# A change to a kernel

A Trainium2 kernel in raw Bass. Each change is traced through the code before it is run; then its result is given, and at the end why.

## The inputs

The reference program's inputs, by name, type and shape:

~~~text
L0_attn_x: float32 [16, 256, 128]
L0_attn_W_kv: float32 [128, 32]
L0_attn_g_kv: float32 [32]
L0_attn_W_kdec: float32 [32, 128]
L0_attn_W_vdec: float32 [32, 128]
L0_attn_W_q: float32 [128, 64]
L0_attn_W_qdec: float32 [64, 128]
L0_attn_W_krope: float32 [128, 512]
L0_attn_W_qrope: float32 [64, 512]
L0_attn_W_o: float32 [128, 128]
L0_ffn_router_w: float32 [128, 8]
L0_ffn_router_b: float32 [8]
L0_ffn_routed_w1: float32 [8, 128, 64]
L0_ffn_routed_w3: float32 [8, 128, 64]
L0_ffn_routed_w2: float32 [8, 64, 128]
L0_ffn_shared_w1: float32 [2, 128, 64]
L0_ffn_shared_w3: float32 [2, 128, 64]
L0_ffn_shared_w2: float32 [2, 64, 128]
L1_attn_Wq: float32 [128, 128]
L1_attn_Wk: float32 [128, 128]
L1_attn_Wv: float32 [128, 128]
L1_attn_Wo: float32 [128, 128]
L1_attn_rel_emb: float32 [32, 16]
L1_ffn_gate_w: float32 [8, 128]
L1_ffn_gate_b: float32 [8]
L1_ffn_w1: float32 [8, 512, 128]
L1_ffn_b1: float32 [8, 512]
L1_ffn_w2: float32 [8, 128, 512]
L1_ffn_b2: float32 [8, 128]
L2_attn_Wq: float32 [128, 256]
L2_attn_Wk: float32 [128, 256]
L2_attn_Wv: float32 [128, 256]
L2_attn_Wo: float32 [256, 128]
L2_ffn_gamma_light: float32 [128]
L2_ffn_wq_light: float32 [128, 512]
L2_ffn_wkv_light: float32 [128, 1024]
L2_ffn_wo_light: float32 [512, 128]
L2_ffn_q_routing_token: float32 [128]
L2_ffn_kv_routing_token: float32 [128]
L2_ffn_gamma_heavy: float32 [128]
L2_ffn_wq_heavy: float32 [128, 512]
L2_ffn_wkv_heavy: float32 [1024, 128]
L2_ffn_wo_heavy: float32 [512, 128]
L3_attn_Wqkv_w: float32 [3072, 128]
L3_attn_Wqkv_b: float32 [3072]
L3_attn_Wo_w: float32 [128, 1024]
L3_attn_Wo_b: float32 [128]
L3_attn_ghost: float32 [16]
L3_ffn_index_b: int32 [256]
L3_ffn_index_t: int32 [256]
L3_ffn_sw1: float32 [64, 128]
L3_ffn_sb1: float32 [64]
L3_ffn_sw2: float32 [64, 128]
L3_ffn_sb2: float32 [64]
L3_ffn_sw3: float32 [128, 64]
L3_ffn_sb3: float32 [128]
L3_ffn_s_ln_g: float32 [64]
L3_ffn_s_ln_b: float32 [64]
L3_ffn_sg_w: float32 [1, 128]
L3_ffn_sg_b: float32 [1]
L3_ffn_eg_w: float32 [8, 128]
L3_ffn_eg_b: float32 [8]
L3_ffn_exp_bias: float32 [8]
L3_ffn_ew1: float32 [8, 64, 128]
L3_ffn_eb1: float32 [8, 64]
L3_ffn_ew2: float32 [8, 64, 128]
L3_ffn_eb2: float32 [8, 64]
L3_ffn_ew3: float32 [8, 128, 64]
L3_ffn_eb3: float32 [8, 128]
L3_ffn_sel_ln_g: float32 [64]
L3_ffn_sel_ln_b: float32 [64]
~~~

## The kernel

This version passes the check below. Parts that the changes do not touch are left out, as marked.

~~~python
import math
from contextlib import ExitStack
import numpy as np
import concourse.bass as bass
from concourse import mybir
ALU = mybir.AluOpType
ACT = mybir.ActivationFunctionType
AX = mybir.AxisListType
F32 = mybir.dt.float32
U32 = mybir.dt.uint32
P = 128
BATCH, SEQ, DM = 16, 256, 128
TILES = BATCH * SEQ // P
TOK = BATCH * SEQ
BIG = 1.0e30
LN_EPS = 1e-5
CREDIT = 1
BANK = 512
# ... lines 19 to 54 left out
    before = np.concatenate([(c < q), (c < q + P)], 1).astype(np.float32)
# ... lines 56 to 78 left out
class Core:
    def __init__(self, nc, ctx, dram):
        self.nc, self.dram = nc, dram
        self.at, table, _ = shape_constants()
        self.X = ctx.enter_context(nc.sbuf_tensor("X", [P, TILES, DM], F32))
        self.XT = ctx.enter_context(nc.sbuf_tensor("XT", [P, (BATCH + 1) * SEQ], F32))
        self.cst = ctx.enter_context(nc.sbuf_tensor("cst", [P, table.shape[1]], F32))
        self.mv = ctx.enter_context(nc.sbuf_tensor("mv", [P, TILES, 2], F32))
        self.rstd = ctx.enter_context(nc.sbuf_tensor("rstd", [P, TILES], F32))
        self.W = [ctx.enter_context(nc.sbuf_tensor(f"W{i}", [P, W_COLS[i]], F32)) for i in range(2)]
        self.bank = [ctx.enter_context(nc.psum_tensor(f"bank{i}", [P, BANK], F32)) for i in range(8)]
# ... lines 90 to 129 left out
def load_weights(core, eng, k):
    for name, rows, cols in WEIGHTS[k]:
        src = core.dram[name]
        if src.shape[0] == 1 and rows > 1:
            src = src.to_broadcast([rows, cols])
# ... lines 135 to 142 left out
def give_credit(sp, credited):
    for s in credited:
        sp.sem_inc(s, 1)
def counter(start):
    total = [start]
    def one_more():
        total[0] += 1
        return total[0]
    return one_more
def carry_waits(core, eng):
    eng.sem_inc(core.carried, 1)
def loaded_count(k):
    return 16 * len(WEIGHTS[k])
# ... lines 156 to 201 stand in the diff
                dve.tensor_scalar(core.rstd[:, :], core.rstd[:, :], 1.0 / DM, None, ALU.mult).then_inc(var_ready, 1)
                dve.wait_ge(std_ready, 1 + CREDIT)
                dve.tensor_scalar(std[:, :], std[:, :], 1e-12 / math.sqrt(DM), None, ALU.max).then_inc(var_ready, 1)
                dve.wait_ge(var_ready, 2 + CREDIT)
                dve.reciprocal(core.rstd[:, :], std[:, :]).then_inc(rstd_ready, 1)
                dve.wait_ge(rstd_ready, 1 + CREDIT)
            else:
                dve.tensor_scalar(core.rstd[:, :], core.mv[:, :, 1], LN_EPS, None, ALU.add).then_inc(var_ready, 1)
# ... lines 210 to 261 stand in the diff
        self.hpc = P // D
        self.chunks = -(-H // self.hpc)
# ... lines 264 to 267 left out
        self.units = [(qt, h, BANK // keys[qt][1]) for qt in range(2)
                      for h in range(0, H, BANK // keys[qt][1])]
        self.two_banks = self.slots > 4
    def rows(self, c):
        return min(self.hpc, self.H - c * self.hpc) * self.D
def attention_stage(core, ctx, n, hd, steps, epilogue, setup=None, moments=True,
                    next_weights=(), head_bias=False, ghost=None, weights_of=None):
    nc, X, XT = core.nc, core.X, core.XT
# ... lines 276 to 282 stand in the diff
    sem = lambda s: new_sem(core, ctx, f"a{n}_{s}", credited)
    mem = ExitStack()
    sb = lambda s, shape, dt=F32: mem.enter_context(nc.sbuf_tensor(f"a{n}_{s}", shape, dt))
    with mem:
        mem.callback(retire, core, credited)
        S0, S1, T0, T1, O0, O1, PRE, EPI = core.bank
        sbank, tbank, obank = [S0, S1], [T0, T1], [O0, O1]
        B = {}
        B["xs"] = sb("xs", [P, SEQ])
        B["q"] = [sb(f"q{i}", [P, hd.chunks, SEQ]) for i in range(2)]
        B["k"] = sb("k", [P, hd.chunks, SEQ])
# ... lines 294 to 302 stand in the diff
        rx = sb("rx", [P, H, dvp])
        rt = sb("rt", [P, slots, P])
        on = sb("on", [P, slots, P])
        B["bias"] = sb("bias", [P, H, SEQ]) if head_bias else None
        S = {}
        for s in ("x_copied", "step_mm", "step_out", "k_spread", "k_out", "scores", "masked", "probs", "turned", "turned_out0",
                  "turned_out1", "values", "recip", "repeated", "rep_turned", "rep_out", "normed", "projected",
                  "residual", "stats", "aggregated", "v_zero", "ghosted",
                  "rope_added", "epilogue", "moments_kept"):
            S[s] = sem(s)
        steps.alloc(sb, sem, B, S)
        B["stat"] = sb("stat", [P, 6])
        B["mv"] = sb("mv", [P, 2])
# ... lines 316 to 318 left out
        ident = core.const("ident")
# ... lines 320 to 324 left out
        EW = 2 if hd.two_banks else 1
        block = mem.enter_context(nc.Block())
        at_slot = [[] for _ in range(U)]
        for j in range(NS):
            at_slot[min(U - 1, 1 + j * (U - 1) // NS)].append(j)
        def unit_runs(u):
            qt, h0, nh = units[u]
            h = h0
            while h < h0 + nh:
                c = h // hd.hpc
# ... lines 335 to 340 stand in the diff
            for k in next_weights:
                load_weights(core, sp, k)
        @block.tensor
# ... lines 344 to 354 stand in the diff
                    if steps.roped:
                        pe.wait_ge(S["rope_added"], (2 * i + b + 1) * NR + CREDIT)
                for h, m, c in unit_runs(u):
                    rows = hd.rows(c)
                    mm = pe.matmul(sbank[s % 2][:, (h - h0) * kw:(h - h0 + m) * kw],
                                   B["q"][b][0:rows, c, qt * P:(qt + 1) * P],
# ... lines 361 to 381 stand in the diff
                    ob = obank[slot // 4] if hd.two_banks else obank[qt]
# ... lines 383 to 389 stand in the diff
                for r in range(EW):
                    ne = (4 * i + e) * EW + r
                    if r == 0:
                        pe.wait_ge(S["repeated"], 4 * i + e + 1 + CREDIT)
                        pe.wait_ge(S["residual"], 4 * i + e + CREDIT)
                    pe.wait_ge(S["rep_out"], ne + CREDIT)
# ... lines 396 to 400 left out
            def epi_project(i, e):
                pe.wait_ge(S["normed"], 4 * i + e + 1 + CREDIT)
                wo = epilogue.wo
                for j in range(slots):
                    mm = pe.matmul(EPI[:, 0:DM], on[:, j, :], wo[:, j * DM:(j + 1) * DM],
                                   start=(j == 0), stop=(j == slots - 1))
                mm.then_inc(S["projected"], 1)
            def step(i, b, j):
                seq = 2 * i + b
                pe.wait_ge(S["step_out"], seq * NS + j + CREDIT)
                if j == 0:
                    pe.wait_ge(S["x_copied"], seq + 1 + CREDIT)
# ... lines 413 to 453 stand in the diff
                    dve.tensor_reduce(top[:, qt, h0:h0 + nh],
                                      sbank[s % 2][:, :].rearrange("p (h k) -> p h k", k=kw), AX.X, ALU.min
# ... lines 456 to 467 stand in the diff
                    dve.reciprocal(rden[:, qt, :], rden[:, qt, :]).then_inc(S["recip"], 1)
                else:
# ... lines 470 to 476 stand in the diff
                    for r in range(2):
                        ins = dve.tensor_tensor(on[:, 4 * r:4 * r + 4, :].rearrange("p a b -> p (a b)"),
                                                obank[r][:, :], rt[:, 4 * r:4 * r + 4, :].rearrange("p a b -> p (a b)"),
                                                ALU.mult)
                else:
                    ins = dve.tensor_tensor(on[:, :, :].rearrange("p a b -> p (a b)"), obank[qt][:, :],
                                            rt[:, :, :].rearrange("p a b -> p (a b)"), ALU.mult)
                ins.then_inc(S["normed"], 1)
            def residual(i, e):
                t = 4 * i + e
# ... lines 487 to 508 stand in the diff
                        dve.wait_ge(S["rope_added"], seq * NR + max(steps.rank(j) - 1, 0) + CREDIT)
                    steps.dve(dve, core, B, S, PRE, j, b % 2, seq).then_inc(S["step_out"], 1)
# ... lines 511 to 555 stand in the diff
                    if r == 0:
                        act.wait_ge(S["normed"], 4 * i + e + CREDIT)
                    act.activation(rt[:, 4 * r:4 * r + 4, :].rearrange("p a b -> p (a b)"), EPI[:, :],
                                   ACT.Copy).then_inc(S["rep_out"], 1)
            def step(i, b, j):
                seq = 2 * i + b
                if steps.engine[j] == "act":
                    act.wait_ge(S["step_mm"], seq * NS + j + 1 + CREDIT)
                    if steps.kinds[j] == "k":
                        act.wait_ge(S["k_spread"], seq * NK + CREDIT)
# ... lines 566 to 584 stand in the diff
                seq = 2 * i + b
                pool.wait_ge(S["step_mm"], seq * NS + CREDIT)
                carry_waits(core, pool)
                steps.copy_x(pool, core, B, S, seq)
                pool.tensor_copy(B["xs"][:, :], XT[:, bass.ds(seq * SEQ, SEQ)]).then_inc(S["x_copied"], 1)
            def step(i, b, j):
# ... lines 591 to 604 left out
                if kind == "k":
# ... lines 606 to 609 left out
                    for c in range(c0, c1):
                        a, z, rows = c * hd.hpc, min(H, (c + 1) * hd.hpc), hd.rows(c)
                        ins = pool.tensor_tensor(
# ... lines 613 to 615 left out
                    ins.then_inc(S["k_spread"], 1)
            def repeat(i, e):
                pool.wait_ge(S["recip"], 4 * i + e + 1 + CREDIT)
                pool.wait_ge(S["rep_turned"], (4 * i + e) * EW + CREDIT)
                carry_waits(core, pool)
                pool.tensor_copy(rx[:, :, :], rden[:, e % 2, :].unsqueeze(2).to_broadcast([P, H, dvp])
                                 ).then_inc(S["repeated"], 1)
# ... lines 623 to 639 stand in the diff
    roped = False
    def alloc(self, sb, sem, B, S):
# ... lines 642 to 645 left out
    def copy_x(self, pool, core, B, S, seq):
        pass
# ... lines 648 to 681 left out
        dve.tensor_tensor(xt, y, xt, ALU.add).then_inc(S["residual"], 1)
def bias_setup_stage(core, ctx, bias):
    nc = core.nc
    credited = []
    sem = lambda s: new_sem(core, ctx, f"bias_{s}", credited)
# ... lines 687 to 689 left out
    with ExitStack() as mem:
        mem.callback(retire, core, credited)
        rows = mem.enter_context(nc.sbuf_tensor("bias_rows_sb", [16, 383], F32))
        block = mem.enter_context(nc.Block())
# ... lines 694 to 705 left out
        def _(dve):
            dve.wait_ge(rows_mm, 1 + CREDIT)
            dve.scalar_tensor_tensor(rows[:, :], core.bank[2][0:16, 0:383], -1.0, core.const("future", 16),
                                     ALU.mult, ALU.add).then_inc(rows_out, 1)
        @block.sync
        def _(sp):
            give_credit(sp, credited)
            sp.wait_ge(rows_out, 1 + CREDIT)
            sp.dma_start(scratch, rows[:, :]).then_inc(rows_stored, 16)
            sp.wait_ge(rows_stored, 16 + CREDIT)
            window = bass.AP(scratch.tensor, 0, [[1, P], [383, 16], [1, SEQ]])
            sp.dma_start(bias, window).then_inc(bias_in, 16)
        @block.scalar
        def _(act):
            for g in range(8):
                act.wait_ge(flip_mm, g + 1 + CREDIT)
                act.activation(bias[:, 2 * g:2 * g + 2, :].rearrange("p h c -> p (h c)"), core.bank[g % 2][:, :],
                               ACT.Copy).then_inc(flip_out, 1)
def l1_attention(core, ctx, next_weights=()):
    hd = Heads(16, 8, 8, [(0, P), (0, SEQ)], causal=True)
    attention_stage(core, ctx, 2, hd, RotarySteps(2), Epilogue(weight(core, 2, "l1_wo")),
                    next_weights=next_weights, head_bias=True)
class PlainSteps(Steps):
# ... lines 729 to 744 left out
    def pe(self, pe, core, B, S, PRE, j, b, seq):
# ... lines 746 to 760 left out
        t, part = divmod(r, per)
        return pe.matmul(PRE[:, :], B["xs"][:, t * P:(t + 1) * P], w[:, part * BANK:(part + 1) * BANK],
                         start=True, stop=True)
    def act(self, act, core, B, S, PRE, j, b, seq):
# ... lines 765 to 771 left out
        for c in range(c0, c1):
            bias = B["nbq"][:, c:c + 1] if q else weight(core, self.stage, self.biases[1])[:, c:c + 1]
            ins = act.activation(dst[:, c, :], PRE[:, (c - c0) * SEQ:(c - c0 + 1) * SEQ], ACT.Identity,
                                 bias=bias, scale=self.scale if q else 1.0)
        return ins
    def dve(self, dve, core, B, S, PRE, j, b, seq):
# ... lines 778 to 782 left out
        t, part = divmod(r, per)
# ... lines 784 to 791 left out
def l2_attention(core, ctx, next_weights=()):
    hd = Heads(16, 16, 16, [(0, P), (0, SEQ)], causal=True)
# ... lines 794 to 804 left out
def l3_attention(core, ctx, next_weights=()):
    hd = Heads(16, 64, 64, [(0, P), (0, SEQ)], causal=True)
# ... lines 807 to 822 left out
    def copy_x(self, pool, core, B, S, seq):
        pool.tensor_tensor(B["kvs"][:, :, :], self.KV[:, bass.ds(seq * 2, 2), :],
                           self.rkv[:, bass.ds(seq * 2, 2)].unsqueeze(2).to_broadcast([P, 2, 32]),
                           ALU.mult).then_inc(S["kv_scaled"], 1)
# ... lines 827 to 860 left out
def latent_stage(core, ctx, KV, rkv):
    nc = core.nc
    credited = []
    sem = lambda s: new_sem(core, ctx, f"kv_{s}", credited)
    x_copied, kv_mm, kv_out, squared, mean_ready, std_ready, rkv_ready, pad_zero = (
        sem("x_copied"), sem("mm"), sem("out"), sem("squared"), sem("mean"), sem("std"), sem("rkv"), sem("pad_zero"))
    with ExitStack() as mem:
        mem.callback(retire, core, credited)
        xs = [mem.enter_context(nc.sbuf_tensor(f"kv_xs{i}", [P, SEQ], F32)) for i in range(2)]
        sq = mem.enter_context(nc.sbuf_tensor("kv_sq", [P, 2, 32], F32))
        std = mem.enter_context(nc.sbuf_tensor("kv_std", [P, TILES], F32))
        block = mem.enter_context(nc.Block())
        @block.sync
        def _(sp):
            give_credit(sp, credited)
        @block.gpsimd
        def _(pool):
            pool.memset(KV[:, TILES:TILES + 2, :], 0.0).then_inc(pad_zero, 1)
            pool.memset(rkv[:, TILES:TILES + 2], 0.0).then_inc(pad_zero, 1)
            with pool.Fori(0, BATCH // 2) as i:
                for b in range(2):
                    pool.wait_ge(kv_mm, 2 * i + CREDIT)
                    carry_waits(core, pool)
                    pool.tensor_copy(xs[b][:, :], core.XT[:, bass.ds((2 * i + b) * SEQ, SEQ)]).then_inc(x_copied, 1)
# ... lines 885 to 913 left out
        def _(act):
            act.wait_ge(mean_ready, BATCH + 1 + CREDIT)
            act.activation(std[:, :], rkv[:, 0:TILES], ACT.Sqrt).then_inc(std_ready, 1)
def l0_attention(core, ctx, next_weights=()):
# ... lines 918 to 921 left out
        hd = Heads(16, 40, 8, [(0, P), (0, SEQ)], causal=True)
# ... lines 923 to 926 left out
def gate_stage(core, ctx, n, w, m, dve_part, act_part, outs, setup=None):
    nc = core.nc
    credited = []
    sem = lambda s: new_sem(core, ctx, f"g{n}_{s}", credited)
    logits_mm, logits_out, logits_turned, dve_done, act_done, ready, turned, turned_out, extra = [
        sem(s) for s in ("logits_mm", "logits_out", "logits_turned", "dve_done", "act_done", "ready", "turned",
                         "turned_out", "extra")]
# ... lines 934 to 936 left out
        LT = mem.enter_context(nc.sbuf_tensor(f"g{n}_LT", [m, TOK], F32))
        sb = lambda s, shape, dt=F32: mem.enter_context(nc.sbuf_tensor(f"g{n}_{s}", shape, dt))
        B = {"logits": core.bank[0][:, 0:TILES * m].rearrange("p (t e) -> p t e", e=m), "sb": sb}
        if setup:
            setup(B)
        ident = core.const("ident")
        block = mem.enter_context(nc.Block())
        @block.sync
        def _(sp):
            give_credit(sp, credited)
# ... lines 947 to 969 left out
        def _(dve):
            dve.wait_ge(core.weights_in[n], loaded_count(n))
            dve.wait_ge(logits_turned, 1 + CREDIT)
            dve_done_so_far = counter(CREDIT)
            dve_part(dve, core, B, dve_done, dve_done_so_far, act_done, ready, extra)
# ... lines 975 to 988 left out
        ins = dve.max(B["vals"][:, t, :], scores[:, t, :])
# ... lines 990 to 992 left out
        ins = dve.max_index(B["idx"][:, t, :], B["vals"][:, t, :], scores[:, t, :])
# ... lines 994 to 998 left out
    stats, aggregated, kept = sems
# ... lines 1000 to 1006 left out
    dve.tensor_copy(joined(core.mv[:, bass.ds(t, 1), :]), B["mv"][:, :]).then_inc(kept, 1)
# ... lines 1008 to 1043 left out
def l0_ffn(core, ctx, next_weights=()):
    nc, X, XT = core.nc, core.X, core.XT
    credited = []
    sem = lambda s: new_sem(core, ctx, f"f0_{s}", credited)
    with ExitStack() as mem:
        mem.callback(retire, core, credited)
        sb = lambda s, shape, dt=F32: mem.enter_context(nc.sbuf_tensor(f"f0_{s}", shape, dt))
# ... lines 1051 to 1055 left out
        B = {"stat": sb("stat", [P, 6]), "mv": sb("mv", [P, 2])}
        up, silu_out, product, hidden, down, residual, stats, aggregated, kept = [
            sem(s) for s in ("up", "silu_out", "product", "hidden", "down", "residual", "stats", "aggregated", "kept")]
        w = lambda s: weight(core, 1, s)
        ident = core.const("ident")
        gate_rows = core.const("gaterows", 8)
        PAIRS = 5
        bank = core.bank
        block = mem.enter_context(nc.Block())
        @block.sync
        def _(sp):
            give_credit(sp, credited)
            for k in next_weights:
                load_weights(core, sp, k)
# ... lines 1070 to 1098 left out
        def _(act):
            with act.Fori(0, 4) as i:
                for u in range(2 * PAIRS):
                    act.wait_ge(up, i * 10 + u + 1 + CREDIT)
                    act.wait_ge(hidden, i * 10 + max(u - 1, 0) + CREDIT)
                    act.activation(act_sb[u % 2][:, :], bank[3 * (u % 2)][:, :], ACT.Silu).then_inc(silu_out, 1)
# ... lines 1105 to 1170 left out
def l1_ffn(core, ctx, next_weights=()):
    nc, X, XT = core.nc, core.X, core.XT
    credited = []
    sem = lambda s: new_sem(core, ctx, f"f1_{s}", credited)
    with ExitStack() as mem:
        mem.callback(retire, core, credited)
        sb = lambda s, shape, dt=F32: mem.enter_context(nc.sbuf_tensor(f"f1_{s}", shape, dt))
# ... lines 1178 to 1184 left out
        B = {"stat": sb("stat", [P, 6]), "mv": sb("mv", [P, 2])}
# ... lines 1186 to 1190 left out
        ident = core.const("ident")
        bank = core.bank
        GB, HB, YB, BB = bank[0:2], bank[2:4], bank[4:8], None
        block = mem.enter_context(nc.Block())
        @block.sync
        def _(sp):
            give_credit(sp, credited)
            for k in next_weights:
                load_weights(core, sp, k)
        @block.gpsimd
        def _(pool):
            with pool.Fori(0, 4) as i:
                for g in range(2):
                    pool.wait_ge(bias_mm, i * 8 + CREDIT)
                    carry_waits(core, pool)
                    pool.tensor_copy(winS[g][:, :], winT[:, bass.ds((2 * i + g) * BANK, BANK)]
                                     ).then_inc(win_copied, 1)
# ... lines 1208 to 1247 left out
        def _(act):
            with act.Fori(0, 4) as i:
                for g in range(2):
                    for c in range(4):
                        act.wait_ge(up, (2 * i + g) * 4 + c + 1 + CREDIT)
                        act.wait_ge(down, i * 8 + CREDIT)
                        act.activation(hid[g][:, c, :], HB[c % 2][:, :], ACT.Relu).then_inc(hidden, 1)
# ... lines 1255 to 1290 left out
    credited = []
    sem = lambda s: new_sem(core, ctx, f"sel_{s}", credited)
# ... lines 1293 to 1295 left out
        sb = lambda s, shape, dt=F32: mem.enter_context(nc.sbuf_tensor(f"sel_{s}", shape, dt))
# ... lines 1297 to 1299 left out
        block = mem.enter_context(nc.Block())
        @block.sync
        def _(sp):
            give_credit(sp, credited)
            for k, name in enumerate(("l3_ib", "l3_it")):
                sp.dma_start(raw[:, k, 0:SELT], core.dram[name + "col"]).then_inc(loaded, 16)
                sp.dma_start(raw[:, k, SELT:C], core.dram[name + "row"].to_broadcast([P, NSEL])).then_inc(loaded, 16)
# ... lines 1307 to 1323 left out
def l3_ffn(core, ctx, next_weights=()):
    nc, X, XT = core.nc, core.X, core.XT
    HF = 64
    GR = TOK // BANK
    NZ = TILES + 8 * SELT
    w = lambda s: weight(core, 7, s)
    ident, bank = core.const("ident"), core.bank
    with ExitStack() as outer:
        osb = lambda s, shape, dt=F32: outer.enter_context(nc.sbuf_tensor(f"f3_{s}", shape, dt))
        M = {"jcol": osb("jcol", [P, SELT]), "jrow": osb("jrow", [P, NSEL])}
        U = osb("U", [P, NZ, HF])
        YS = osb("YS", [P, SELT, P + 1])
        jshift = osb("jshift", [P, SELT, GR])
        selected_stage(core, ctx, M)
        credited = []
        sem = lambda s: new_sem(core, ctx, f"f3a_{s}", credited)
# ... lines 1340 to 1368 left out
            def _(sp):
                give_credit(sp, credited)
            @block.gpsimd
            def _(pool):
                with pool.Fori(0, GR // 2) as i:
                    for g in range(2):
                        pool.wait_ge(up, 2 * i + CREDIT)
                        carry_waits(core, pool)
                        pool.tensor_copy(xs[g][:, :], XT[:, bass.ds((2 * i + g) * BANK, BANK)]).then_inc(x_copied, 1)
# ... lines 1378 to 1562 left out
        credited = []
# ... lines 1564 to 1571 left out
            B = {"stat": sb("stat", [P, 6]), "mv": sb("mv", [P, 2])}
# ... lines 1573 to 1580 left out
            def _(sp):
                give_credit(sp, credited)
# ... lines 1583 to 1622 left out
            def _(act):
                with act.Fori(0, GR // 2) as i:
                    for g in range(2):
                        G = 2 * i + g
                        act.wait_ge(turned, G + 1 + CREDIT)
                        act.wait_ge(out_mm, 2 * i + CREDIT)
                        act.activation(zT[g][:, :], ZB[g][0:HF, :], ACT.Copy).then_inc(turned_out, 1)
# ... lines 1630 to 1665 left out
    nc, XT = core.nc, core.XT
    R = 2 * BATCH
    credited = []
    sem = lambda s: new_sem(core, ctx, f"r_{s}", credited)
    with ExitStack() as mem:
        mem.callback(retire, core, credited)
        sb = lambda s, shape, dt=F32: mem.enter_context(nc.sbuf_tensor(f"r_{s}", shape, dt))
        s, t, junk, sc, u, sel = [sb(n, [R, SEQ]) for n in ("s", "t", "junk", "sc", "u", "sel")]
        smax, na, m, S, L = [sb(n, [R, 1]) for n in ("smax", "na", "m", "S", "L")]
# ... lines 1675 to 1682 left out
        logk, before, ident = core.const("logk", R), core.const("before"), core.const("ident")
        bank = core.bank
        block = mem.enter_context(nc.Block())
        @block.sync
        def _(sp):
            give_credit(sp, credited)
# ... lines 1689 to 1709 left out
        def _(pool):
            pool.wait_ge(exped, 1 + CREDIT)
            with pool.Fori(0, BATCH // 2) as i:
                for b in range(2):
                    pool.wait_ge(spread, 2 * i + CREDIT)
                    pool.tensor_tensor(row[b][:, :], sc[:, :],
                                       ident[0:R, bass.ds(2 * i + b, 1)].to_broadcast([R, SEQ]),
                                       ALU.mult).then_inc(row_ready, 1)
# ... lines 1718 to 1804 left out
def l2_ffn(core, ctx, next_weights=()):
# ... lines 1806 to 1819 left out
        core = Core(nc, ctx, dram)
        normalize_stage(core, ctx, 0, first=True, next_weights=(0, 1))
        l0_attention(core, ctx)
        normalize_stage(core, ctx, 1, next_weights=(2,))
        l0_ffn(core, ctx)
        normalize_stage(core, ctx, 2, next_weights=(3,))
        l1_attention(core, ctx)
        normalize_stage(core, ctx, 3, next_weights=(4,))
        l1_ffn(core, ctx)
        normalize_stage(core, ctx, 4, next_weights=(5,))
        l2_attention(core, ctx)
        normalize_stage(core, ctx, 5, next_weights=(6,))
        l2_ffn(core, ctx)
        normalize_stage(core, ctx, 6, next_weights=(7,))
# ... lines 1834 to 1836 left out
        normalize_stage(core, ctx, 8, last=True)
# ... lines 1838 to 1927 left out
    given, dram = {}, {}
# ... lines 1929 to 1931 left out
        dram[name] = nc.dram_tensor("in_" + name, a.shape, mybir.dt.from_np(a.dtype), kind="ExternalInput").ap()
# ... lines 1933 to 1936 left out
~~~

## The check

Each version is built for the chip and then run in the instruction-level simulator with its race detector on. The run must end, and the outputs must be finite and agree with the reference within bounds. A version can fail by a data race, a semaphore race, a deadlock, NaN or inf, wrong values, a read of memory that it has not written, or a refusal by the build. The simulator fills memory that was never written with NaN and refuses most reads of bytes that still belong to an earlier tile.

## Change 1, to the kernel above

~~~diff
--- before.py
+++ after.py
@@ -156,46 +156,49 @@
 def normalize_stage(core, ctx, n, first=False, last=False, unit=False, next_weights=()):
     nc, X, XT = core.nc, core.X, core.XT
     G = 4
+    GROUPS = TILES // G
     SQUARES = 8
+    LOADS = 4 if first else 0
+    BY_ACT = 5
     credited = []
     sem = lambda s: new_sem(core, ctx, f"n{n}_{s}", credited)
     with ExitStack() as mem:
         mem.callback(retire, core, credited)
-        ring = mem.enter_context(nc.sbuf_tensor(f"n{n}_ring", [P, 2, G, DM], F32))
         std = mem.enter_context(nc.sbuf_tensor(f"n{n}_std", [P, TILES], F32))
-        sq = mem.enter_context(nc.sbuf_tensor(f"n{n}_sq", [P, SQUARES if unit else 1, DM], F32))
-        x_loaded, var_ready, std_ready, rstd_ready = sem("x_loaded"), sem("var_ready"), sem("std_ready"), sem("rstd_ready")
-        tile_normed, group_turned, group_stored, group_kept, out_stored = (
-            sem("tile_normed"), sem("group_turned"), sem("group_stored"), sem("group_kept"), sem("out_stored"))
-        pad_zero, squared = sem("pad_zero"), sem("squared")
+        sq = mem.enter_context(nc.sbuf_tensor(f"n{n}_sq", [P, SQUARES, DM], F32)) if unit else None
+        normed = mem.enter_context(nc.sbuf_tensor(f"n{n}_unit", [P, TILES, DM], F32)) if unit else X
+        x_loaded = [sem(f"x_loaded{k}") for k in range(LOADS)]
+        var_ready, std_ready, rstd_ready = sem("var_ready"), sem("std_ready"), sem("rstd_ready")
+        group_normed, group_turned, out_stored, squared = (
+            sem("group_normed"), sem("group_turned"), sem("out_stored"), sem("squared"))
         ident = core.const("ident")
-        kept = not (first or unit)
         block = mem.enter_context(nc.Block())
         @block.sync
         def _(sp):
             give_credit(sp, credited)
             if first:
                 sp.dma_start(core.cst[:, :], core.dram["consts"]).then_inc(core.consts_in, 16)
-                sp.dma_start(X[:, :, :], core.dram["x"].rearrange("(t p) d -> p t d", p=P)).then_inc(x_loaded, 16)
+                x = core.dram["x"].rearrange("(t p) d -> p t d", p=P)
+                for k in range(LOADS):
+                    part = slice(k * TILES // LOADS, (k + 1) * TILES // LOADS)
+                    sp.dma_start(X[:, part, :], x[:, part, :]).then_inc(x_loaded[k], 16)
             for k in next_weights:
                 load_weights(core, sp, k)
             if last:
                 out = core.dram["out"].rearrange("(t p) d -> p t d", p=P)
-                with sp.Fori(0, TILES // (2 * G)) as i:
-                    for k in range(2):
-                        sp.wait_ge(group_kept, 2 * i + k + 1 + CREDIT)
-                        sp.dma_start(out[:, bass.ds((2 * i + k) * G, G), :],
-                                     X[:, bass.ds((2 * i + k) * G, G), :]).then_inc(out_stored, 16)
-                sp.wait_ge(out_stored, 16 * (TILES // G) + CREDIT)
+                for g in range(GROUPS):
+                    sp.wait_ge(group_normed, g + 1 + CREDIT)
+                    sp.dma_start(out[:, g * G:(g + 1) * G, :], X[:, g * G:(g + 1) * G, :]).then_inc(out_stored, 16)
+                sp.wait_ge(out_stored, 16 * GROUPS + CREDIT)
         @block.vector
         def _(dve):
             if first:
-                dve.memset(XT[:, TOK:], 0.0).then_inc(pad_zero, 1)
-                dve.wait_ge(x_loaded, 16 + CREDIT)
+                dve.memset(XT[:, TOK:], 0.0)
             elif unit:
                 squared_so_far = counter(CREDIT)
                 for c in range(0, TILES, SQUARES):
-                    dve.tensor_tensor(sq[:, :, :], X[:, c:c + SQUARES, :], X[:, c:c + SQUARES, :], ALU.mult).then_inc(squared, 1)
+                    dve.tensor_tensor(sq[:, :, :], X[:, c:c + SQUARES, :], X[:, c:c + SQUARES, :], ALU.mult
+                                      ).then_inc(squared, 1)
                     dve.wait_ge(squared, squared_so_far())
                     dve.tensor_reduce(core.rstd[:, c:c + SQUARES], sq[:, :, :], AX.X, ALU.add).then_inc(squared, 1)
                     dve.wait_ge(squared, squared_so_far())
@@ -210,52 +213,42 @@
                 dve.wait_ge(std_ready, 1 + CREDIT)
                 dve.reciprocal(core.rstd[:, :], std[:, :]).then_inc(rstd_ready, 1)
                 dve.wait_ge(rstd_ready, 1 + CREDIT)
-            with dve.Fori(0, TILES // (2 * G)) as i:
-                for k in range(2):
-                    dve.wait_ge(group_turned, 2 * i + CREDIT)
-                    if kept:
-                        dve.wait_ge(group_kept, 2 * i + CREDIT)
-                    for g in range(G):
-                        src = X[:, bass.ds((2 * i + k) * G + g, 1), :].rearrange("p t d -> p (t d)")
-                        t = (2 * i + k) * G + g
-                        if first:
-                            dve.tensor_copy(ring[:, k, g, :], src).then_inc(tile_normed, 1)
-                        elif unit:
-                            dve.tensor_scalar(ring[:, k, g, :], src, core.rstd[:, bass.ds(t, 1)], None,
-                                              ALU.mult).then_inc(tile_normed, 1)
-                        else:
-                            dve.tensor_scalar(ring[:, k, g, :], src,
-                                              core.mv[:, bass.ds(t, 1), 0], core.rstd[:, bass.ds(t, 1)],
-                                              ALU.subtract, ALU.mult).then_inc(tile_normed, 1)
-        @block.gpsimd
-        def _(pool):
-            if not kept:
-                return
-            with pool.Fori(0, TILES // (2 * G)) as i:
-                for k in range(2):
-                    pool.wait_ge(tile_normed, (2 * i + k + 1) * G + CREDIT)
-                    carry_waits(core, pool)
-                    pool.tensor_copy(X[:, bass.ds((2 * i + k) * G, G), :], ring[:, k, :, :]).then_inc(group_kept, 1)
+            for t in range(TILES):
+                if first:
+                    break
+                if unit:
+                    ins = dve.tensor_scalar(normed[:, t, :], X[:, t, :], core.rstd[:, t:t + 1], None, ALU.mult)
+                else:
+                    ins = dve.tensor_scalar(X[:, t, :], X[:, t, :], core.mv[:, t, 0:1], core.rstd[:, t:t + 1],
+                                            ALU.subtract, ALU.mult)
+                if t % G == G - 1:
+                    ins.then_inc(group_normed, 1)
+            if not last:
+                for g in range(BY_ACT, GROUPS):
+                    dve.wait_ge(group_turned, g + 1 + CREDIT)
+                    dve.tensor_copy(XT[:, g * BANK:(g + 1) * BANK], core.bank[g][:, :])
         @block.tensor
         def _(pe):
             pe.wait_ge(core.consts_in, 16)
-            with pe.Fori(0, TILES // (2 * G)) as i:
-                for k in range(2):
-                    pe.wait_ge(tile_normed, (2 * i + k + 1) * G + CREDIT)
-                    pe.wait_ge(group_stored, 2 * i + CREDIT)
-                    for g in range(G):
-                        mm = pe.transpose(core.bank[k][:, g * P:(g + 1) * P], ring[:, k, g, :], ident)
-                    mm.then_inc(group_turned, 1)
+            if last:
+                return
+            for g in range(GROUPS):
+                if first:
+                    pe.wait_ge(x_loaded[g * LOADS // GROUPS], 16 + CREDIT)
+                else:
+                    pe.wait_ge(group_normed, g + 1 + CREDIT)
+                for t in range(G):
+                    mm = pe.transpose(core.bank[g][:, t * P:(t + 1) * P], normed[:, g * G + t, :], ident)
+                mm.then_inc(group_turned, 1)
         @block.scalar
         def _(act):
             if not first:
                 act.wait_ge(var_ready, 1 + CREDIT)
                 act.activation(std[:, :], core.rstd[:, :], ACT.Sqrt).then_inc(std_ready, 1)
-            with act.Fori(0, TILES // (2 * G)) as i:
-                for k in range(2):
-                    act.wait_ge(group_turned, 2 * i + k + 1 + CREDIT)
-                    act.activation(XT[:, bass.ds((2 * i + k) * BANK, BANK)], core.bank[k][:, :],
-                                   ACT.Copy).then_inc(group_stored, 1)
+            if not last:
+                for g in range(BY_ACT):
+                    act.wait_ge(group_turned, g + 1 + CREDIT)
+                    act.activation(XT[:, g * BANK:(g + 1) * BANK], core.bank[g][:, :], ACT.Copy)
 class Heads:
     def __init__(self, H, D, dv, keys, causal=False):
         self.H, self.D, self.dv, self.causal = H, D, dv, causal
@@ -276,7 +269,9 @@
     wk = n if weights_of is None else weights_of
     H, dv, dvp, hps, slots, keys, units = hd.H, hd.dv, hd.dvp, hd.hps, hd.slots, hd.keys, hd.units
     U = len(units)
-    LT, LV = 2, 3
+    LT, LV = (3, 5) if U >= 8 else (2, 3)
+    LE = LV - 1 if hd.two_banks else LV
+    TAIL = LE + (6 if moments else 3)
     per_qt = [sum(1 for u in units if u[0] == qt) for qt in range(2)]
     last_of = [per_qt[0] - 1, U - 1]
     credited = []
@@ -294,9 +289,10 @@
         B["kx"] = [sb(f"kx{i}", [P, H, SEQ]) for i in range(2)]
         B["v"] = [sb(f"v{i}", [P, 2, H, dvp]) for i in range(2)]
         masked = hd.causal
-        sm = [sb(f"sm{i}", [P, BANK]) for i in range(3)] if masked else None
-        pr = [sb(f"pr{i}", [P, BANK]) for i in range(3)]
-        pt = [sb(f"pt{i}", [P, BANK]) for i in range(2)]
+        R = 4
+        sm = [sb(f"sm{i}", [P, BANK]) for i in range(R)] if masked else None
+        pr = [sb(f"pr{i}", [P, BANK]) for i in range(R)]
+        pt = [sb(f"pt{i}", [P, BANK]) for i in range(R)]
         top = sb("top", [P, 2, H])
         den = sb("den", [P, 2, H])
         rden = sb("rden", [P, 2, H])
@@ -335,6 +331,25 @@
                 m = min(h0 + nh, (c + 1) * hd.hpc) - h
                 yield h, m, c
                 h += m
+        def end_of(e):
+            return (e // 2) * U + last_of[e % 2]
+        def slots_of_pair(eng, slot):
+            for s in range(2 * U):
+                slot(0, s)
+            with eng.Fori(1, BATCH // 2) as i:
+                for s in range(2 * U):
+                    slot(i, s)
+            for s in range(TAIL):
+                slot(BATCH // 2, s)
+        def lagging(i, s, lag):
+            u = s - lag
+            if (u >= 0 and in_pair(i, s)) or (u < 0 and not (isinstance(i, int) and i == 0)):
+                return [u]
+            return []
+        def in_pair(i, s):
+            return not (isinstance(i, int) and i == BATCH // 2)
+        def ending(i, s, lag):
+            return [e for e in range(-4, 4) if end_of(e) == s - lag and lagging(i, s, lag)]
         @block.sync
         def _(sp):
             give_credit(sp, credited)
@@ -344,11 +359,11 @@
         def _(pe):
             pe.wait_ge(core.weights_in[wk], loaded_count(wk))
             def scores(i, s):
-                b, u = divmod(s, U)
+                b, u = divmod(s % (2 * U), U)
                 qt, h0, nh = units[u]
                 k0, kw = keys[qt]
                 read = S["masked"] if masked else S["probs"]
-                pe.wait_ge(read, i * 2 * U + max(s - 1, 0) + CREDIT)
+                pe.wait_ge(read, total(i, 2 * U, s - 1) + CREDIT)
                 if u == 0:
                     pe.wait_ge(S["k_spread"], (2 * i + b + 1) * NK + CREDIT)
                     pe.wait_ge(S["step_out"], (2 * i + b + 1) * NS + CREDIT)
@@ -361,21 +376,21 @@
                                    B["kx"][b][0:rows, h:h + m, k0:k0 + kw], start=True, stop=True)
                 mm.then_inc(S["scores"], 1)
             def turn(i, s):
-                b, u = divmod(s, U)
+                b, u = divmod(s % (2 * U), U)
                 pe.wait_ge(S["probs"], i * 2 * U + s + 1 + CREDIT)
                 out = S["turned_out%d" % (s % 2)]
                 pe.wait_ge(out, i * U + s // 2 + CREDIT)
                 for j in range(4):
-                    mm = pe.transpose(tbank[s % 2][:, j * P:(j + 1) * P], pr[s % 3][:, j * P:(j + 1) * P], ident)
+                    mm = pe.transpose(tbank[s % 2][:, j * P:(j + 1) * P], pr[s % R][:, j * P:(j + 1) * P], ident)
                 mm.then_inc(S["turned"], 1)
             def values(i, s):
-                b, u = divmod(s, U)
+                b, u = divmod(s % (2 * U), U)
                 qt, h0, nh = units[u]
                 k0, kw = keys[qt]
                 pe.wait_ge(S["turned_out%d" % (s % 2)], i * U + s // 2 + 1 + CREDIT)
                 if h0 == 0:
-                    e = b * 2 + qt
-                    pe.wait_ge(S["normed"], 4 * i + max(e - (0 if hd.two_banks else 1), 0) + CREDIT)
+                    e = s // U * 2 + qt
+                    pe.wait_ge(S["normed"], total(i, 4, e - (0 if hd.two_banks else 1)) + CREDIT)
                 nb = kw // P
                 for h in range(h0, h0 + nh):
                     slot, j = divmod(h, hps)
@@ -383,7 +398,7 @@
                     o = ob[j * dvp:(j + 1) * dvp, (slot % 4) * P:(slot % 4 + 1) * P]
                     for kb in range(nb):
                         col = ((h - h0) * nb + kb) * P
-                        mm = pe.matmul(o, B["v"][b][:, k0 // P + kb, h, :], pt[s % 2][:, col:col + P],
+                        mm = pe.matmul(o, B["v"][b][:, k0 // P + kb, h, :], pt[s % R][:, col:col + P],
                                        start=(kb == 0), stop=(kb == nb - 1))
                 mm.then_inc(S["values"], 1)
             def epi_turn(i, e):
@@ -413,41 +428,39 @@
                 steps.pe(pe, core, B, S, PRE, j, b % 2, seq).then_inc(S["step_mm"], 1)
             for j in range(NS):
                 step(0, 0, j)
-            with pe.Fori(0, BATCH // 2) as i:
-                for s in range(2 * U + LV + 4):
-                    if s < 2 * U:
-                        scores(i, s)
-                        b, u = divmod(s, U)
-                        for j in at_slot[u]:
-                            step(i, b + 1, j)
-                    if LT <= s < 2 * U + LT:
-                        turn(i, s - LT)
-                    if LV <= s < 2 * U + LV:
-                        values(i, s - LV)
-                    for e in range(4):
-                        end = (e // 2) * U + last_of[e % 2]
-                        if s == end + 3:
-                            epi_turn(i, e)
-                        if s == end + 5:
-                            epi_project(i, e)
+            def slot(i, s):
+                if in_pair(i, s):
+                    scores(i, s)
+                    b, u = divmod(s, U)
+                    for j in at_slot[u]:
+                        step(i, b + 1, j)
+                for v in lagging(i, s, LT):
+                    turn(i, v)
+                for v in lagging(i, s, LV):
+                    values(i, v)
+                for e in ending(i, s, LE + 2):
+                    epi_project(i, e)
+                for e in ending(i, s, LE):
+                    epi_turn(i, e)
+            slots_of_pair(pe, slot)
         @block.vector
         def _(dve):
             dve.wait_ge(core.weights_in[wk], loaded_count(wk))
             for b in range(2):
                 dve.memset(B["v"][b][:, :, :, :], 0.0).then_inc(S["v_zero"], 1)
             def mask(i, s):
-                b, u = divmod(s, U)
+                b, u = divmod(s % (2 * U), U)
                 qt, h0, nh = units[u]
                 k0, kw = keys[qt]
                 dve.wait_ge(S["scores"], i * 2 * U + s + 1 + CREDIT)
                 if masked:
-                    dve.wait_ge(S["probs"], i * 2 * U + max(s - 2, 0) + CREDIT)
+                    dve.wait_ge(S["probs"], total(i, 2 * U, s - R + 1) + CREDIT)
                     carry_waits(core, dve)
                     m0 = SEQ - kw
                     for h in range(nh):
                         mk = B["bias"][:, h0 + h, m0:SEQ] if head_bias else causal[:, m0:SEQ]
                         ins = dve.tensor_tensor_reduce(
-                            sm[s % 3][:, h * kw:(h + 1) * kw], sbank[s % 2][:, h * kw:(h + 1) * kw], mk,
+                            sm[s % R][:, h * kw:(h + 1) * kw], sbank[s % 2][:, h * kw:(h + 1) * kw], mk,
                             1.0, 3.0e38, ALU.add, ALU.min, top[:, qt, h0 + h:h0 + h + 1])
                     ins.then_inc(S["masked"], 1)
                 else:
@@ -456,12 +469,12 @@
                                       ).then_inc(S["masked"], 1)
             def turn_out(i, s):
                 dve.wait_ge(S["turned"], i * 2 * U + s + 1 + CREDIT)
-                dve.wait_ge(S["values"], i * 2 * U + max(s - 1, 0) + CREDIT)
-                dve.tensor_copy(pt[s % 2][:, :], tbank[s % 2][:, :]).then_inc(S["turned_out0"], 1)
+                dve.wait_ge(S["values"], total(i, 2 * U, s - R + 1) + CREDIT)
+                dve.tensor_copy(pt[s % R][:, :], tbank[s % 2][:, :]).then_inc(S["turned_out0"], 1)
             def recip(i, e):
                 qt = e % 2
-                dve.wait_ge(S["probs"], i * 2 * U + (e // 2) * U + last_of[qt] + 1 + CREDIT)
-                dve.wait_ge(S["repeated"], 4 * i + max(e - 1, 0) + CREDIT)
+                dve.wait_ge(S["probs"], i * 2 * U + end_of(e) + 1 + CREDIT)
+                dve.wait_ge(S["repeated"], total(i, 4, e - 1) + CREDIT)
                 if ghost:
                     dve.tensor_tensor(rden[:, qt, :], den[:, qt, :], weight(core, wk, ghost), ALU.add).then_inc(S["ghosted"], 1)
                     dve.wait_ge(S["ghosted"], 4 * i + e + 1 + CREDIT)
@@ -470,7 +483,7 @@
                     dve.reciprocal(rden[:, qt, :], den[:, qt, :]).then_inc(S["recip"], 1)
             def norm(i, e):
                 qt = e % 2
-                dve.wait_ge(S["values"], i * 2 * U + (e // 2) * U + last_of[qt] + 1 + CREDIT)
+                dve.wait_ge(S["values"], i * 2 * U + end_of(e) + 1 + CREDIT)
                 dve.wait_ge(S["rep_out"], (4 * i + e + 1) * EW + CREDIT)
                 dve.wait_ge(S["projected"], 4 * i + e + CREDIT)
                 if hd.two_banks:
@@ -487,22 +500,27 @@
                 dve.wait_ge(S["projected"], 4 * i + e + 1 + CREDIT)
                 xt = X[:, bass.ds(t, 1), :].rearrange("p t d -> p (t d)")
                 epilogue.dve(dve, core, B, S, i, e, xt, EPI[:, 0:DM])
-                if moments:
-                    dve.wait_ge(S["residual"], t + 1 + CREDIT)
-                    dve.wait_ge(S["moments_kept"], t + CREDIT)
-                    carry_waits(core, dve)
-                    dve.bn_stats(B["stat"][:, :], xt).then_inc(S["stats"], 1)
-                    dve.wait_ge(S["stats"], t + 1 + CREDIT)
-                    carry_waits(core, dve)
-                    dve.bn_aggr(B["mv"][:, :], B["stat"][:, :]).then_inc(S["aggregated"], 1)
-                    dve.wait_ge(S["aggregated"], t + 1 + CREDIT)
-                    dve.tensor_copy(joined(core.mv[:, bass.ds(t, 1), :]), B["mv"][:, :]).then_inc(S["moments_kept"], 1)
+            def tile_stats(i, e):
+                t = 4 * i + e
+                dve.wait_ge(S["residual"], t + 1 + CREDIT)
+                dve.wait_ge(S["moments_kept"], t + CREDIT)
+                carry_waits(core, dve)
+                dve.bn_stats(B["stat"][:, :], joined(X[:, bass.ds(t, 1), :])).then_inc(S["stats"], 1)
+            def tile_aggregate(i, e):
+                dve.wait_ge(S["stats"], 4 * i + e + 1 + CREDIT)
+                carry_waits(core, dve)
+                dve.bn_aggr(B["mv"][:, :], B["stat"][:, :]).then_inc(S["aggregated"], 1)
+            def keep_moments(i, e):
+                t = 4 * i + e
+                dve.wait_ge(S["aggregated"], t + 1 + CREDIT)
+                dve.tensor_copy(joined(core.mv[:, bass.ds(t, 1), :]), B["mv"][:, :]).then_inc(S["moments_kept"], 1)
             def step(i, b, j):
                 seq = 2 * i + b
                 if steps.engine[j] == "dve":
                     dve.wait_ge(S["step_mm"], seq * NS + j + 1 + CREDIT)
                     if steps.kinds[j] == "v":
                         dve.wait_ge(S["v_zero"], 2 + CREDIT)
+                        dve.wait_ge(S["values"], total(i, 2 * U, (b - 1) * U) + CREDIT)
                     if steps.kinds[j] == "k" and not steps.roped:
                         dve.wait_ge(S["k_spread"], seq * NK + CREDIT)
                     if steps.roped and steps.kinds[j] in "qk":
@@ -511,45 +529,51 @@
             steps.before(dve, core, B, S)
             for j in range(NS):
                 step(0, 0, j)
-            with dve.Fori(0, BATCH // 2) as i:
-                for s in range(2 * U + LV + 4):
-                    if s < 2 * U:
-                        b, u = divmod(s, U)
-                        mask(i, s)
-                        for j in at_slot[u]:
-                            step(i, b + 1, j)
-                    if LT <= s < 2 * U + LT and (s - LT) % 2 == 0:
-                        turn_out(i, s - LT)
-                    for e in range(4):
-                        end = (e // 2) * U + last_of[e % 2]
-                        if s == end + 1:
-                            recip(i, e)
-                        if s == end + 4:
-                            norm(i, e)
-                        if s == end + 5:
-                            residual(i, e)
+            def slot(i, s):
+                if in_pair(i, s):
+                    mask(i, s)
+                    b, u = divmod(s, U)
+                    for j in at_slot[u]:
+                        step(i, b + 1, j)
+                for v in lagging(i, s, LT):
+                    if v % 2 == 0:
+                        turn_out(i, v)
+                for e in ending(i, s, 1):
+                    recip(i, e)
+                if moments:
+                    for e in ending(i, s, LE + 5):
+                        keep_moments(i, e)
+                    for e in ending(i, s, LE + 4):
+                        tile_aggregate(i, e)
+                    for e in ending(i, s, LE + 3):
+                        tile_stats(i, e)
+                for e in ending(i, s, LE + 2):
+                    residual(i, e)
+                for e in ending(i, s, LE + 1):
+                    norm(i, e)
+            slots_of_pair(dve, slot)
         @block.scalar
         def _(act):
             act.wait_ge(core.weights_in[wk], loaded_count(wk))
             def probs(i, s):
-                b, u = divmod(s, U)
+                b, u = divmod(s % (2 * U), U)
                 qt, h0, nh = units[u]
                 k0, kw = keys[qt]
                 act.wait_ge(S["masked"], i * 2 * U + s + 1 + CREDIT)
-                act.wait_ge(S["turned"], i * 2 * U + max(s - 2, 0) + CREDIT)
+                act.wait_ge(S["turned"], total(i, 2 * U, s - R + 1) + CREDIT)
                 if u in (0, per_qt[0]):
-                    e = 2 * b + qt
-                    act.wait_ge(S["recip"], 4 * i + max(e - 1, 0) + CREDIT)
-                src = sm[s % 3] if masked else sbank[s % 2]
+                    e = s // U * 2 + qt
+                    act.wait_ge(S["recip"], total(i, 4, e - 1) + CREDIT)
+                src = sm[s % R] if masked else sbank[s % 2]
                 for h in range(nh):
-                    ins = act.activation(pr[s % 3][:, h * kw:(h + 1) * kw], src[:, h * kw:(h + 1) * kw], ACT.Exp,
+                    ins = act.activation(pr[s % R][:, h * kw:(h + 1) * kw], src[:, h * kw:(h + 1) * kw], ACT.Exp,
                                          bias=top[:, qt, h0 + h:h0 + h + 1], scale=-1.0,
                                          accum_out=den[:, qt, h0 + h:h0 + h + 1])
                 ins.then_inc(S["probs"], 1)
             def turn_out(i, s):
                 act.wait_ge(S["turned"], i * 2 * U + s + 1 + CREDIT)
-                act.wait_ge(S["values"], i * 2 * U + max(s - 1, 0) + CREDIT)
-                act.activation(pt[s % 2][:, :], tbank[s % 2][:, :], ACT.Copy).then_inc(S["turned_out1"], 1)
+                act.wait_ge(S["values"], total(i, 2 * U, s - R + 1) + CREDIT)
+                act.activation(pt[s % R][:, :], tbank[s % 2][:, :], ACT.Copy).then_inc(S["turned_out1"], 1)
             def rep_out(i, e):
                 for r in range(EW):
                     act.wait_ge(S["rep_turned"], (4 * i + e) * EW + r + 1 + CREDIT)
@@ -566,19 +590,18 @@
                     steps.act(act, core, B, S, PRE, j, b % 2, seq).then_inc(S["step_out"], 1)
             for j in range(NS):
                 step(0, 0, j)
-            with act.Fori(0, BATCH // 2) as i:
-                for s in range(2 * U + LV + 4):
-                    if s < 2 * U:
-                        b, u = divmod(s, U)
-                        probs(i, s)
-                        for j in at_slot[u]:
-                            step(i, b + 1, j)
-                    if LT <= s < 2 * U + LT and (s - LT) % 2 == 1:
-                        turn_out(i, s - LT)
-                    for e in range(4):
-                        end = (e // 2) * U + last_of[e % 2]
-                        if s == end + 3:
-                            rep_out(i, e)
+            def slot(i, s):
+                if in_pair(i, s):
+                    probs(i, s)
+                    b, u = divmod(s, U)
+                    for j in at_slot[u]:
+                        step(i, b + 1, j)
+                for v in lagging(i, s, LT):
+                    if v % 2 == 1:
+                        turn_out(i, v)
+                for e in ending(i, s, LE):
+                    rep_out(i, e)
+            slots_of_pair(act, slot)
         @block.gpsimd
         def _(pool):
             def copy_x(i, b):
@@ -623,17 +646,18 @@
             copy_x(0, 0)
             for j in range(NS):
                 step(0, 0, j)
-            with pool.Fori(0, BATCH // 2) as i:
-                for s in range(2 * U + 4):
-                    for e in range(4):
-                        if s == (e // 2) * U + last_of[e % 2] + 1:
-                            repeat(i, e)
-                    if s < 2 * U:
-                        b, u = divmod(s, U)
-                        if u == 0:
-                            copy_x(i, b + 1)
-                        for j in at_slot[u]:
-                            step(i, b + 1, j)
+            def slot(i, s):
+                for e in ending(i, s, 1):
+                    repeat(i, e)
+                if in_pair(i, s):
+                    b, u = divmod(s, U)
+                    if u == 0:
+                        copy_x(i, b + 1)
+                    for j in at_slot[u]:
+                        step(i, b + 1, j)
+            slots_of_pair(pool, slot)
+def total(i, each, k):
+    return max(i * each + k, 0) if isinstance(i, int) else i * each + k
 def joined(ap):
     return ap.rearrange("p t d -> p (t d)")
 class Steps:
~~~

### Trace

1. Hunks in order.
 - `normalize_stage` head: ring and `tile_normed`, `group_stored`, `group_kept`, `pad_zero` go. `x_loaded[k]` (4), `group_normed` and `normed` (X itself, or 16 KiB when unit) come. X is loaded in four DMAs, and the output is stored in eight.
 - Its engine bodies: loops unrolled over 8 groups, one PSUM bank each. ACT copies groups 0-4 to XT, DVE copies 5-7. Pool has no work.
 - Attention head: `LT, LV`, `LE`, `TAIL`; rings `sm`, `pr`, `pt` become 4 deep.
 - `slots_of_pair`, `lagging`, `ending`: the drain of a pair moves into the next pair, with pair 0 peeled and a tail at i = 8.
 - PE, DVE, ACT and Pool bodies: wait counts through `total`, modulo `R`, moments split over three slots, and a new `values` wait for v steps.

2. First normalize. TILES = 32, G = 4, GROUPS = 8. `x_loaded[g * LOADS // GROUPS]`: g = 0,1 use load 0 (tiles 0-7), and g = 7 uses load 3 (tiles 24-31). Each load has its own semaphore and is waited for at 16 + CREDIT, so no partial sum of two DMAs can meet the wait. `normed` is X here. This closes.

3. Other normalizes. Is the in-place X write safe? `tensor_scalar(X[:, t, :], X[:, t, :], ...)` reads and writes the same elements, not a shifted overlap. `core.rstd` is ready by `dve.wait_ge(rstd_ready, 1 + CREDIT)`. Scalars `core.mv[:, t, 0:1]` and `core.rstd[:, t:t + 1]` are both [P,1] F32, which is legal. PE waits `group_normed >= g + 1 + CREDIT`; the increment sits on the group's fourth instruction, and the Trainium skill describes VectorE as strict FIFO. No later instruction of the stage writes those tiles.

4. PSUM there: group g has `core.bank[g]`, 4 × 128 fp32 = one 2 KiB bank. PE fills it once, and one reader follows after `group_turned >= g + 1 + CREDIT`. ACT and DVE own different banks, so no collision is possible. XT columns g*512 to g*512+511 are disjoint from each other and from the pad `XT[:, TOK:]`.

5. These XT copies and the memset raise no semaphore. Does anything in the block need them? No reader of XT is in the block. In the old form the last `group_stored` and `pad_zero` were waited for by nobody either, so the handover rests on the block's end; its code is not printed. For `last`, PE returns and sync stores group g after `group_normed`; the final wait is 16*8 + 1, exactly the sum of all eight DMAs plus credit. For unit, `sq` is reused only after the `squared` wait that follows the reduce.

6. Attention geometry. Printed heads have H = 16 and keys 128 and 256 wide: 4 + 8 units, U = 12, `last_of` = [3, 11]. LT = 3, LV = 5; LE = 5, or 4 with two banks. `end_of(e)` for e = -4..3 is -21, -13, -9, -1, 3, 11, 15, 23.

7. Is every unit done once? Pair 0 at slot 4 gives values(u = -1): skipped by the i == 0 test. Slot 23 gives u = 18. Pair 1 at slot 0 gives u = -5 (19 of pair 0), at slot 4 u = -1, at slot 5 u = 0. Tail i = 8 accepts only u < 0, so slots 0-4 finish pair 7. The longest lag is LE + 5, with e = -1 at tail slot LE + 4 < LE + 6. Without moments, residual falls at LE + 1 < LE + 3. Nothing is dropped or doubled.

8. Negative indices. s = -1: `s % 2` = 1, `s % R` = 3, and `s // 2` = -1, so the wait is i*12 - 1 + CREDIT, the count of earlier odd units. 24 is divisible by 4 and 2, so slots agree across pairs. `b` comes from `s % (2 * U)`: -1 gives b = 1, u = 11. `e = s // U * 2 + qt` gives -1. X indices 4*i + e stay in 0..31. Pool's last copy is seq 16, inside XT's 17 sequences.

9. Rings. mask(s) overwrites sm of s-4 after probs >= s-3. probs(s) overwrites pr after turned >= s-3. turn_out(s) overwrites pt after values >= s-3. All three are exactly the reader of s-4 finished. scores(s) waits masked >= s-1, so the bank of s-2 is free; tbank is guarded by the `turned_out` of s-2. `top` was last read 12 units earlier, covered by the same probs wait.

10. Output banks. One-bank form: values at h0 = 0 waits normed >= e-1, so norm(e-2) has left `obank[qt]`. Two-bank form: it waits normed >= e, so both banks are free. Norm waits values of `end_of(e) + 1`. EPI runs turn, rep_out, norm, project, residual, each waited for, and the next turn waits `residual`.

11. Could cross-slot waits form a cycle? Two-bank norm at DVE slot end+5 needs values(end) at PE slot end+5, before which PE needs, among others, masked >= slot-1 and turned_out from slot end+3. Residual at end+LE+2 needs project in PE's same slot; that follows normed from the slot before. Values of the next e at PE slot end+6 needs norm at end+5. Pool repeat(2) at slot 16 needs epi_turn(1), at PE slot 16 when LE = 5; that needs repeat(1), Pool slot 12, and step outputs of earlier steps. No Pool work later than slot 16's repeat is visibly needed. Repeat(0) at slot 4 against epi_turn(-1) at PE slot 4 is the same case.

12. The added `dve.wait_ge(S["values"], total(i, 2 * U, (b - 1) * U) + CREDIT)`. Buffer v[b%2] was last read by sequence 2i+b-2, whose values end at count (2i+b-1)*12 = 24i + (b-1)*12. That is the correct count. Hang? For b = 1 it waits on values(-1), at PE slot 4, behind scores(4), which needs masks 0-2, and behind PE's steps in slots up to 4. A v step at slot 1 would hang, or one whose successor falls in slot 4. The list of kinds is left out. Steps sit at 1 + j*11//NS; `t, part = divmod(r, per)` takes an r distinct from j, suggesting v follows q and k. With q, k, v, v they would fall at 1, 3, 6, 9, past slot 4. Not fully closed by printed lines, but nothing printed shows a hang.

13. q and kx buffers: PE issues scores of seq-2 before the step matmuls of seq, and matmuls complete in program order, so a wait on step_mm covers q. The Pool waits for kx are partly left out, but scores did not gain lag.

14. Moments: stats(e) at LE+3 needs kept(e-1) at end(e-1)+LE+5. The closest ends are 4 apart: 11+LE+5 = 16+LE < 15+LE+3. `stat` and `mv` are rewritten only after `moments_kept`. bn_stats waits `residual`, so X is final.

15. Space: the rings grow by 4 × 2 KiB = 8 KiB; `W_COLS` is left out, so the total cannot be formed. The unit stage's extra 16 KiB comes outside attention's buffers.

16. Forecast: every wait count agrees with its reader. The riskiest access is the v write while old values drain, closed by the added `S["values"]` wait; leftover doubt lies in the v step order and in space. A pass is expected.

Verdict before the run: it passes the check (chance of passing: 83 in 100).

### Result

The version failed with a semaphore race.

~~~text
SemaphoreRace: PE (I-3596) waits for semaphore $113 n1_group_normed >= 2, which can be met by SP (I-3533) (incremented it to 1), DVE (I-3557) (incremented it to 2) and also by DVE (I-3557) (incremented it to 2), DVE (I-3561) (incremented it to 3), DVE (I-3565) (incremented it to 4), DVE (I-3569) (incremented it to 5): on hardware the wait may pass after either.
~~~

## Trying a fix

The message says that PE's wait for `group_normed` >= 2 counts SP's credit (to 1) and DVE I-3557 (to 2), but DVE's own increments, I-3557 with I-3561 and later ones, could also meet it. The old DVE loop first waited for `group_turned` >= 2 * i + CREDIT, whose credit follows in SP's order; the unrolled `for t in range(TILES)` waits for neither credit. I-3561 is thus ordered after neither PE's wait nor SP's credit. PE makes the same slip on `group_turned`: its old `group_stored` wait is gone, and the `group_normed` credit likely precedes. Stage 0 is covered by DMAs issued after the credits. Each producer must see its semaphore's credit before incrementing; waiting on that very semaphore needs no assumption about `new_sem` order.

~~~diff
--- before.py
+++ after.py
@@ -214,4 +214,5 @@
                 dve.reciprocal(core.rstd[:, :], std[:, :]).then_inc(rstd_ready, 1)
                 dve.wait_ge(rstd_ready, 1 + CREDIT)
+            dve.wait_ge(group_normed, CREDIT)
             for t in range(TILES):
                 if first:
@@ -233,4 +234,5 @@
             if last:
                 return
+            pe.wait_ge(group_turned, CREDIT)
             for g in range(GROUPS):
                 if first:
~~~

Both new waits count only SP's credit, and all other increments of their semaphores follow on the waiting engine, so they add no race and no cycle. Every later increment is then ordered after the credit, which closes the named wait and those of ACT, DVE and SP. No space changes. The remaining risk is a second fault in the attention stage, where step kinds rest on left-out lines; the printed counts there agree. Chance of passing: 80 in 100.

The patched version passed the check.

The pass confirms the missing credit order, though the patched version was not run on a chip. The patch adds that order and keeps the unrolled form; the slip on `group_turned` is mended too, but that hunk was not tested alone. "Each producer must see its semaphore's credit" is too strong: a wait on a later credit also serves, and so does an order that puts the uncounted increment after the consumer's wait. That the `group_turned` credit "follows in SP's order" rests on the left-out `new_sem`.

## Why change 1 failed

The deciding rule, which the message applies, is this: an increment that a wait did not count, and that could make up its sum in place of one that it did count, must be ordered after that wait, or after all the increments that it did count, the credit included. In the passing kernel the DVE's wait on `group_turned`, a semaphore created after `tile_normed`, supplied that order, likely by the order of the credits.

By the code's arithmetic only the checker objects: the credit adds at most 1, so a value of g + 2 always contains g + 1 DVE increments, and a late credit only delays PE.

The trace in hindsight. Step 3 went wrong. It quoted `group_normed >= g + 1 + CREDIT`, noted that the increment sits on the group's fourth instruction, and closed on VectorE's FIFO order. FIFO orders the DVE's increments among themselves, not against SP's. Running the wait for 2 with SP late would have shown two DVE increments making up the sum. Step 4's statements about banks and columns hold, but it accepted `group_turned` in the same way, by its threshold alone.

Step 1 also omitted that the DVE's waits on `group_turned` and `group_kept` were removed from before its tile loop, and no step asked what those waits had ordered besides ring reuse. Step 16's "every wait count agrees with its reader" checked thresholds against readers, not which increments can make up the sum. The counts recounted in steps 6 to 10 and 14 hold. Step 12 left the v step order open; the patched version passes, so no hang arises there.

To carry over. When a change drops a back-pressure wait in a kernel that gives each semaphore a credit from another engine, check that every increment a wait does not count, and that could make up its sum in place of one it counts, is still ordered after that wait, or after all the increments it counts, the credit included; otherwise the checker sees two ways to meet one threshold.
